# A change to a kernel

A Trainium2 kernel in Tile for eight cores. Each change is traced through the code before it is run; then its result is given, and at the end why.

## The inputs

From the reference program:

~~~python
kernel_name = 'mk_flamingo_gated_d1_seqx_r8_0db9f5'
~~~

The reference program's inputs, by name, type and shape, before any split over the cores:

~~~text
x: bfloat16 [32, 64, 512]
ctx_4096: bfloat16 [32, 64, 512]
g_xattn: bfloat16 [1]
g_ffn: bfloat16 [1]
L0_xattn_Wq: bfloat16 [512, 4096]
L0_xattn_Wk: bfloat16 [512, 512]
L0_xattn_Wv: bfloat16 [512, 512]
L0_xattn_Wo: bfloat16 [4096, 512]
L0_ffn_router_w: bfloat16 [512, 16]
L0_ffn_router_b: bfloat16 [16]
L0_ffn_router_bias: bfloat16 [16]
L0_ffn_ew1: bfloat16 [16, 512, 128]
L0_ffn_eb1: bfloat16 [16, 128]
L0_ffn_ew2: bfloat16 [16, 512, 128]
L0_ffn_eb2: bfloat16 [16, 128]
L0_ffn_ew3: bfloat16 [16, 128, 512]
L0_ffn_eb3: bfloat16 [16, 512]
L0_ffn_sw1: bfloat16 [512, 256]
L0_ffn_sb1: bfloat16 [256]
L0_ffn_sw2: bfloat16 [512, 256]
L0_ffn_sb2: bfloat16 [256]
L0_ffn_sw3: bfloat16 [256, 512]
L0_ffn_sb3: bfloat16 [512]
~~~

## The kernel

This version passes the check below.

~~~python
import math
from concourse import bass, mybir
from concourse.libnrt import (
    PhysicalAddress,
    get_dma_mask_from_physical,
    logical_to_physical_core_id,
)
from concourse.masks import make_identity
BF = mybir.dt.bfloat16
F32 = mybir.dt.float32
ALU = mybir.AluOpType
ACT = mybir.ActivationFunctionType
AX = mybir.AxisListType
D = 512
KT = 4
NB = 4
NG = 4
NH = 8
E = 16
EPS = 1e-5
SCALE = 1.0 / math.sqrt(128.0)
def input_shard_spec():
    ax = ("core_a", "core_b", "hbm")
    return {"x": (ax, None, None), "ctx_4096": (ax, None, None)}
def kernel(tc, ins, outs):
    nc = tc.nc
    ins = {n: v[tuple(slice(None) for _ in v.shape)] for n, v in ins.items()}
    x, ctx = ins["x"], ins["ctx_4096"]
    out = outs[0][:, :, :]
    xf = x.rearrange("(i b) s d -> i (b s) d", i=2)
    cf = ctx.rearrange("(i b) s d -> i (b s) d", i=2)
    outf = out.rearrange("(r i b) s d -> r i (b s) d", r=8, i=2)
    import contextlib
    with contextlib.ExitStack() as st:
        cp = st.enter_context(tc.sbuf_pool(name="const", bufs=1))
        wp = st.enter_context(tc.sbuf_pool(name="work", bufs=3))
        ps = st.enter_context(tc.psum_pool(name="ps", bufs=1))
        ms = st.enter_context(tc.manual_schedule(engines={
            mybir.EngineType.PE, mybir.EngineType.Activation, mybir.EngineType.DVE, mybir.EngineType.SP}))
        nc.scalar.preload_act_table_set("natural_log_exp_and_others")
        ident = cp.tile([128, 128], BF, name="ident")
        make_identity(nc, ident[:])
        eps = cp.tile([128, 1], F32, name="eps")
        nc.vector.memset(eps[:], EPS)
        x_sb = cp.tile([128, 2, D], BF, name="x_sb")
        c_sb = cp.tile([128, 2, D], BF, name="c_sb")
        nc.sync.dma_start(out=x_sb[:, 0, :], in_=xf[0])
        nc.scalar.dma_start(out=x_sb[:, 1, :], in_=xf[1])
        nc.sync.dma_start(out=c_sb[:, 0, :], in_=cf[0])
        nc.scalar.dma_start(out=c_sb[:, 1, :], in_=cf[1])
        wk = cp.tile([128, KT, D], BF, name="wk")
        wv = cp.tile([128, KT, D], BF, name="wv")
        wq_d = ins["L0_xattn_Wq"].rearrange("(p k) n -> p k n", k=KT)
        wo_d = ins["L0_xattn_Wo"].rearrange("(g h p) n -> g p h n", g=NG, p=128)
        wqp = [cp.tile([128, 2, KT, NH * 128], BF, name=f"wq{j}", tag=f"wq{j}") for j in range(2)]
        wq = [wqp[g // 2][:, g % 2] for g in range(NG)]
        wo = [cp.tile([128, NH, D], BF, name=f"wo{g}") for g in range(NG)]
        def load_q(g):
            nc.sync.dma_start(out=wq[g], in_=wq_d[:, :, g * 1024:(g + 1) * 1024])
        def load_o(g):
            nc.sync.dma_start(out=wo[g][:], in_=wo_d[g])
        nc.sync.dma_start(out=wk[:], in_=ins["L0_xattn_Wk"].rearrange("(p k) n -> p k n", k=KT))
        for z in range(2):
            nc.sync.dma_start(out=wq[0][:, :, z * 512:(z + 1) * 512], in_=wq_d[:, :, z * 512:(z + 1) * 512])
        nc.sync.dma_start(out=wv[:], in_=ins["L0_xattn_Wv"].rearrange("(p k) n -> p k n", k=KT))
        for g in range(1, NG):
            load_q(g)
        for g in range(NG):
            load_o(g)
        brow = cp.tile([36, 128], BF, name="brow")
        nc.gpsimd.dma_start(out=brow[0:16, :], in_=ins["L0_ffn_eb1"])
        nc.gpsimd.dma_start(out=brow[16:32, :], in_=ins["L0_ffn_eb2"])
        nc.gpsimd.dma_start(out=brow[32:34, :], in_=ins["L0_ffn_sb1"].rearrange("(a p) -> a p", p=128))
        nc.gpsimd.dma_start(out=brow[34:36, :], in_=ins["L0_ffn_sb2"].rearrange("(a p) -> a p", p=128))
        b3 = cp.tile([17, D], BF, name="b3")
        nc.gpsimd.dma_start(out=b3[0:16, :], in_=ins["L0_ffn_eb3"])
        nc.gpsimd.dma_start(out=b3[16:17, :], in_=ins["L0_ffn_sb3"].unsqueeze(0))
        rw = cp.tile([128, KT, E], BF, name="rw")
        nc.gpsimd.dma_start(out=rw[:], in_=ins["L0_ffn_router_w"].rearrange("(p k) n -> p k n", k=KT))
        rbb = cp.tile([128, 2, E], BF, name="rbb")
        nc.gpsimd.dma_start(out=rbb[:, 0, :], in_=ins["L0_ffn_router_b"].partition_broadcast(128))
        nc.gpsimd.dma_start(out=rbb[:, 1, :], in_=ins["L0_ffn_router_bias"].partition_broadcast(128))
        gg = cp.tile([128, 2], BF, name="gg")
        nc.gpsimd.dma_start(out=gg[:, 0:1], in_=ins["g_xattn"].partition_broadcast(128))
        nc.gpsimd.dma_start(out=gg[:, 1:2], in_=ins["g_ffn"].partition_broadcast(128))
        sw1 = cp.tile([128, KT, 256], BF, name="sw1")
        sw2 = cp.tile([128, KT, 256], BF, name="sw2")
        sw3 = cp.tile([128, 2, D], BF, name="sw3")
        nc.sync.dma_start(out=sw1[:], in_=ins["L0_ffn_sw1"].rearrange("(p k) n -> p k n", k=KT))
        nc.sync.dma_start(out=sw2[:], in_=ins["L0_ffn_sw2"].rearrange("(p k) n -> p k n", k=KT))
        nc.sync.dma_start(out=sw3[:], in_=ins["L0_ffn_sw3"].rearrange("(a p) n -> p a n", p=128))
        ew1, ew2, ew3 = [], [], []
        for q in range(4):
            a = cp.tile([128, 4, KT, 128], BF, name=f"ew1_{q}")
            b = cp.tile([128, 4, KT, 128], BF, name=f"ew2_{q}")
            c = cp.tile([128, 4, D], BF, name=f"ew3_{q}")
            es = slice(4 * q, 4 * q + 4)
            nc.sync.dma_start(out=a[:], in_=ins["L0_ffn_ew1"][es].rearrange("e (p k) n -> p e k n", k=KT))
            nc.sync.dma_start(out=b[:], in_=ins["L0_ffn_ew2"][es].rearrange("e (p k) n -> p e k n", k=KT))
            nc.sync.dma_start(out=c[:], in_=ins["L0_ffn_ew3"][es].rearrange("e p n -> p e n"))
            ew1.append(a); ew2.append(b); ew3.append(c)
        def ln_stats(srcs, tag):
            n = len(srcs)
            mv = wp.tile([128, n, 2], F32, name=f"mv{tag}")
            for i, s in enumerate(srcs):
                stt = wp.tile([128, 6], F32, name=f"bst{tag}{i}", tag="bst")
                nc.vector.bn_stats(out=stt[:], in_=s)
                nc.vector.bn_aggr(out=mv[:, i, :], in_=stt[:])
            return mv
        def ln_rstd(mv, n, tag):
            rs = wp.tile([128, n], F32, name=f"rs{tag}")
            nc.scalar.activation(rs[:], mv[:, :, 1], ACT.Ln, bias=eps[:])
            nc.scalar.activation(rs[:], rs[:], ACT.Exp, scale=-0.5)
            return rs
        def ln_apply(src, dst, mv, rs, i):
            nc.vector.tensor_scalar(out=dst, in0=src, scalar1=mv[:, i, 0:1], scalar2=rs[:, i:i + 1], op0=ALU.subtract, op1=ALU.mult)
        hsT = cp.tile([128, KT, NB, 128], BF, name="hsT")
        def transpose_rows(src):
            pt = ps.tile([128, KT, 128], BF, name="pt", tag="T", bufs=2)
            sv = src.rearrange("p (c k) -> p k c", k=KT)
            for k in range(KT):
                nc.tensor.transpose(pt[:, k, :], sv[:, k, :], ident[:])
            return pt
        mvx = ln_stats([x_sb[:, i, :] for i in range(2)], "a")
        for i in range(2):
            pt = transpose_rows(c_sb[:, i, :])
            nc.scalar.copy(hsT[:, :, 2 * i:2 * i + 2, 0:64], pt[:].rearrange("p k (b s) -> p k b s", b=2))
        rsx = ln_rstd(mvx, 2, "a")
        xns = []
        for i in range(2):
            xn = wp.tile([128, D], BF, name=f"xn{i}", tag="xn", bufs=2)
            ln_apply(x_sb[:, i, :], xn[:], mvx, rsx, i)
            xns.append(xn)
        for i in range(2):
            pt = transpose_rows(xns[i][:])
            (nc.vector.tensor_copy if i == 0 else nc.scalar.copy)(
                hsT[:, :, 2 * i:2 * i + 2, 64:128], pt[:].rearrange("p k (b s) -> p k b s", b=2))
        kT = cp.tile([128, NG, NB, 128], BF, name="kT")
        vv = cp.tile([128, NB, D], BF, name="vv")
        qT = [cp.tile([128, NB, NH, 64], BF, name=f"qT{g}") for g in range(NG)]
        oT = cp.tile([128, NG, NH, 256], BF, name="oT")
        def k_proj(g):
            pk = ps.tile([128, D], F32, name="pk", tag="Q", bufs=2)
            for k in range(KT):
                nc.tensor.matmul(pk[:], wk[:, k, g * 128:(g + 1) * 128], hsT[:, k].rearrange("p b s -> p (b s)"), start=k == 0, stop=k == KT - 1)
            nc.vector.tensor_scalar_mul(kT[:, g].rearrange("p b s -> p (b s)"), pk[:], SCALE)
        def v_proj(b):
            pk = ps.tile([128, D], F32, name="pk", tag="Q", bufs=2)
            for k in range(KT):
                nc.tensor.matmul(pk[:], hsT[:, k, b, :], wv[:, k, :], start=k == 0, stop=k == KT - 1)
            nc.vector.tensor_copy(vv[:, b, :], pk[:])
        def q_proj(g, hp, on_dve=False, t=None):
            bs = slice(0, NB) if t is None else slice(2 * t, 2 * t + 2)
            nb = bs.stop - bs.start
            pq = ps.tile([128, 2, nb, 64], F32, name="pq", tag="Q", bufs=2)
            for hh in range(2):
                h = 2 * hp + hh
                for k in range(KT):
                    nc.tensor.matmul(pq[:, hh], wq[g][:, k, h * 128:(h + 1) * 128], hsT[:, k, bs, 64:128], start=k == 0, stop=k == KT - 1)
            dst = qT[g][:, bs, 2 * hp:2 * hp + 2, :].rearrange("p b h s -> p h b s")
            (nc.vector.tensor_copy if on_dve else nc.scalar.copy)(dst, pq[:])
        po = [ps.tile([128, D], F32, name=f"po{i}", tag="P", bufs=2) for i in range(2)]
        def o_proj(g, t, half):
            for h in range(4 * half, 4 * half + 4):
                nc.tensor.matmul(po[t][:], oT[:, g, h, t * 128:(t + 1) * 128], wo[g][:, h, :], start=g == 0 and h == 0, stop=g == 3 and h == 7)
        def s_stage(g, b):
            s_ps = ps.tile([128, 4, 128], F32, name="s_ps", tag="S", bufs=2)
            for j in range(4):
                nc.tensor.matmul(s_ps[:, j, :], qT[g][:, b, 2 * j:2 * j + 2, :].rearrange("p h s -> p (h s)"), kT[:, g, b, :], start=True, stop=True)
            nm = wp.tile([128, 4], F32, name="nm", tag="nm")
            nc.vector.tensor_reduce(out=nm[:], in_=s_ps[:], axis=AX.X, op=ALU.max, negate=True)
            p_sb = wp.tile([128, 4, 128], BF, name="p_sb", tag="p_sb")
            sm = wp.tile([128, 4], F32, name="sm", tag="sm")
            for j in range(4):
                nc.scalar.activation(p_sb[:, j, :], s_ps[:, j, :], ACT.Exp, bias=nm[:, j:j + 1], scale=1.0, accum_out=sm[:, j:j + 1])
            return p_sb, sm
        def norm_stage(p_sb, sm):
            ri = wp.tile([128, 4], F32, name="ri", tag="ri")
            nc.vector.reciprocal(ri[:], sm[:])
            pn = wp.tile([128, 4, 128], BF, name="pn", tag="pn", bufs=3)
            nc.gpsimd.tensor_mul(pn[:], p_sb[:], ri[:].unsqueeze(2).to_broadcast([128, 4, 128]))
            return pn
        def t_stage(pn):
            t_ps = ps.tile([128, 4, 128], BF, name="t_ps", tag="T", bufs=2)
            for j in range(4):
                nc.tensor.transpose(t_ps[:, j, :], pn[:, j, :], ident[:])
            pT = wp.tile([128, 4, 128], BF, name="pT", tag="pT", bufs=2)
            nc.vector.tensor_copy(pT[:], t_ps[:])
            return pT
        def av_stage(g, b, pT):
            o_ps = ps.tile([128, NH, 64], F32, name="o_ps", tag="T", bufs=2)
            nc.tensor.matmul(o_ps[:].rearrange("p h s -> p (h s)"), vv[:, b, g * 128:(g + 1) * 128], pT[:].rearrange("p j c -> p (j c)"), start=True, stop=True)
            nc.vector.tensor_copy(oT[:, g, :, b * 64:(b + 1) * 64], o_ps[:])
        x1 = cp.tile([128, 2, D], F32, name="x1")
        xT = cp.tile([128, 2, KT, 128], BF, name="xT")
        gT = cp.tile([17, 2, 128], BF, name="gT")
        tg = cp.tile([128, 2], F32, name="tg")
        nc.scalar.activation(tg[:], gg[:], ACT.Exp, scale=2.0)
        nc.vector.tensor_scalar_add(tg[:], tg[:], 1.0)
        nc.vector.reciprocal(tg[:], tg[:])
        nc.vector.tensor_scalar(out=tg[:], in0=tg[:], scalar1=-2.0, scalar2=1.0, op0=ALU.mult, op1=ALU.add)
        tie_i = cp.tile([128, E], mybir.dt.int32, name="tie_i")
        nc.gpsimd.iota(tie_i[:], pattern=[[1, E]], base=0, channel_multiplier=0)
        rbias = cp.tile([128, E], F32, name="rbias")
        nc.vector.tensor_copy(rbias[:], tie_i[:])
        nc.vector.scalar_tensor_tensor(out=rbias[:], in0=rbias[:], scalar=-5e-7, in1=rbb[:, 1, :], op0=ALU.mult, op1=ALU.add)
        g8 = cp.tile([128, 2, 8], F32, name="g8")
        nc.vector.memset(g8[:], -1e30)
        gate = cp.tile([128, 2, E + 1], BF, name="gate")
        nc.vector.memset(gate[:], 1.0)
        def chain(t):
            nc.vector.scalar_tensor_tensor(out=x1[:, t, :], in0=po[t][:], scalar=tg[:, 0:1], in1=x_sb[:, t, :], op0=ALU.mult, op1=ALU.add)
            yield
            mv = ln_stats([x1[:, t, :]], f"b{t}")
            rs = ln_rstd(mv, 1, f"b{t}")
            yield
            xn = wp.tile([128, D], BF, name=f"xm{t}", tag="xn", bufs=2)
            ln_apply(x1[:, t, :], xn[:], mv, rs, 0)
            yield
            pt = transpose_rows(xn[:])
            nc.vector.tensor_copy(xT[:, t], pt[:])
            yield
            lg_ps = ps.tile([128, E], F32, name="lg_ps", tag="T", bufs=2)
            for k in range(KT):
                nc.tensor.matmul(lg_ps[:], xT[:, t, k, :], rw[:, k, :], start=k == 0, stop=k == KT - 1)
            lg = wp.tile([128, E], F32, name="lg", tag="lg")
            nc.vector.tensor_add(lg[:], lg_ps[:], rbb[:, 0, :])
            yield
            nlm = wp.tile([128, 1], F32, name="nlm", tag="nlm")
            nc.vector.tensor_reduce(out=nlm[:], in_=lg[:], axis=AX.X, op=ALU.max, negate=True)
            pe_ = wp.tile([128, E], F32, name="pe_", tag="pe_")
            pse = wp.tile([128, 1], F32, name="pse", tag="pse")
            nc.scalar.activation(pe_[:], lg[:], ACT.Exp, bias=nlm[:], scale=1.0, accum_out=pse[:])
            yield
            pri = wp.tile([128, 1], F32, name="pri", tag="pri")
            nc.vector.reciprocal(pri[:], pse[:])
            yield
            sc = wp.tile([128, E], F32, name="sc", tag="sc")
            nc.vector.scalar_tensor_tensor(out=sc[:], in0=pe_[:], scalar=pri[:], in1=rbias[:], op0=ALU.mult, op1=ALU.add)
            yield
            nc.vector.tensor_reduce(out=g8[:, t, 0:4], in_=sc[:].rearrange("p (a b) -> p a b", b=4), axis=AX.X, op=ALU.max)
            yield
            gs8 = wp.tile([128, 8], F32, name="gs8", tag="gs8")
            nc.vector.max(out=gs8[:], in_=g8[:, t, :])
            yield
            msk = wp.tile([128, 4], F32, name="msk", tag="msk")
            nc.vector.tensor_scalar(out=msk[:], in0=g8[:, t, 0:4], scalar1=gs8[:, 1:2], scalar2=1.0, op0=ALU.is_ge, op1=ALU.subtract)
            yield
            mg = wp.tile([128, E], F32, name="mg", tag="mg")
            nc.vector.scalar_tensor_tensor(
                out=mg[:].rearrange("p (a b) -> p a b", b=4),
                in0=msk[:].unsqueeze(2).to_broadcast([128, 4, 4]), scalar=1e30,
                in1=sc[:].rearrange("p (a b) -> p a b", b=4), op0=ALU.mult, op1=ALU.add)
            yield
            ms8 = wp.tile([128, 8], F32, name="ms8", tag="ms8")
            nc.vector.max(out=ms8[:], in_=mg[:])
            yield
            nc.vector.scalar_tensor_tensor(out=gate[:, t, 0:E], in0=mg[:], scalar=ms8[:, 1:2], in1=sc[:], op0=ALU.is_ge, op1=ALU.mult)
            yield
            gate_T(t)
            yield
        def gate_T(t):
            gT_ps = ps.tile([17, 128], BF, name="gT_ps", tag="T", bufs=2)
            nc.tensor.transpose(gT_ps[:], gate[:, t, :], ident[:])
            nc.vector.tensor_copy(gT[:, t, :], gT_ps[:])
        bT = cp.tile([128, 36], F32, name="bT")
        nh = [0]
        def hidden(t, w1, w2, b1, b2):
            nh[0] += 1
            hp = ps.tile([128, 2, 128], F32, name="hp", tag="QT"[nh[0] // 2 % 2], bufs=2)
            for j, w in enumerate((w1, w2)):
                for k in range(KT):
                    nc.tensor.matmul(hp[:, j, :], w(k), xT[:, t, k, :], start=k == 0, stop=k == KT - 1)
            sl = wp.tile([128, 128], BF, name="sl", tag="sl")
            nc.scalar.activation(sl[:], hp[:, 0, :], ACT.Silu, bias=b1)
            hh = wp.tile([128, 128], BF, name="hh", tag="hh", bufs=4)
            nc.vector.scalar_tensor_tensor(out=hh[:], in0=hp[:, 1, :], scalar=b2, in1=sl[:], op0=ALU.add, op1=ALU.mult)
            return hh
        def shared_hidden(t, a):
            cs = slice(a * 128, a * 128 + 128)
            return hidden(t, lambda k: sw1[:, k, cs], lambda k: sw2[:, k, cs], bT[:, 32 + a:33 + a], bT[:, 34 + a:35 + a])
        def expert_hidden(t, e):
            q, r = divmod(e, 4)
            return hidden(t, lambda k: ew1[q][:, r, k, :], lambda k: ew2[q][:, r, k, :], bT[:, e:e + 1], bT[:, 16 + e:17 + e])
        y = [None, None]
        def down(t, h, w3, first=False):
            nc.tensor.matmul(y[t][:], h, w3, start=first, stop=False)
        def gate_bc(t, q):
            gp = ps.tile([128, 4, 128], F32, name="gp", tag="S", bufs=2)
            for z in range(4):
                e = 4 * q + z
                nc.tensor.matmul(gp[:, z, :], gate[:, t, e:e + 1].to_broadcast([128, 128]), ident[:], start=True, stop=True)
            return gp
        res = [cp.tile([128, D], BF, name=f"res{t}") for t in range(2)]
        rv = [cp.tile([128, 8, D], BF, name=f"rv{t}", tag=f"wq{t}") for t in range(2)]
        ccs = []
        def moe(t, sh, side=iter(())):
            y[t] = ps.tile([128, D], F32, name=f"y{t}", tag="P", bufs=2)
            pend = [(h[:], sw3[:, a, :]) for a, h in enumerate(sh)]
            nd = 0
            for e in range(E):
                q, r = divmod(e, 4)
                if r == 0:
                    gp = gate_bc(t, q)
                hh = expert_hidden(t, e)
                hg = wp.tile([128, 128], BF, name="hg", tag="hg", bufs=4)
                nc.vector.tensor_mul(hg[:], hh[:], gp[:, r, :])
                pend.append((hg[:], ew3[q][:, r, :]))
                if len(pend) > 2:
                    down(t, *pend.pop(0), first=nd == 0)
                    nd += 1
                for _ in range(2):
                    next(side, None)
            for p in pend:
                down(t, *p)
            nc.tensor.matmul(y[t][:], gT[:, t, :], b3[:], start=False, stop=True)
            nc.vector.scalar_tensor_tensor(out=res[t][:], in0=y[t][:], scalar=tg[:, 1:2], in1=x1[:, t, :], op0=ALU.mult, op1=ALU.add)
            nc.sync.dma_start(out=outf[0, t], in_=res[t][:])
            if t == 0:
                ccs.append(st.enter_context(tc.collective(
                    replica_groups=[list(range(8))], shared_outs=[r[:] for r in rv], sems=2)))
            cc = ccs[0]
            for arm in tc.SwitchCoreId([mybir.EngineType.Pool, mybir.EngineType.SP]):
                rank = arm.logical % 8
                if rank == 0:
                    if t == 0:
                        cc.wait_entry_barrier(synchronizes=[r[:] for r in rv])
                    cc.wait_inc(cc.sems[t], 7 * 8, acquire=[rv[t][:]])
                    nc.sync.dma_start(out=outf[1:8, t].rearrange("r p d -> p r d"), in_=rv[t][:, 1:8, :])
                else:
                    src = arm.pa.phys
                    dst = logical_to_physical_core_id(arm.logical - rank, arm.node_id_4, trn_type="TRN2")
                    mask = get_dma_mask_from_physical(src, dst)
                    pa = PhysicalAddress.from_phys(dst)
                    es = [e for e in range(16) if mask >> e & 1][:8]
                    m = sum(1 << e for e in es)
                    cc.remote_dma(rv[t][:, rank, :], res[t][:], remote_sem=cc.sems[t], pid=pa.pnc, routing_id=pa.rid, dma_engine_mask=m)
        def O(g, t):
            return [lambda h=h: o_proj(g, t, h) for h in range(2)]
        def Q(g, ps_, t=None):
            return [lambda p=p: q_proj(g, p, t=t) for p in ps_]
        def V(*bs):
            return [lambda b=b: v_proj(b) for b in bs]
        units = [(g, 2 * t + b) for t in range(2) for g in range(NG) for b in range(2)]
        fills = [
            V(0) + Q(1, (0, 1)), V(1) + Q(1, (2, 3)),
            Q(2, (0, 1)), Q(2, (2, 3)),
            Q(3, (0, 1), 0) + O(0, 0)[:1], Q(3, (2, 3), 0) + O(0, 0)[1:],
            O(1, 0), V(2, 3),
            O(2, 0), Q(3, (0,), 1),
            O(3, 0), Q(3, (1, 2), 1),
            O(0, 1)[:1], Q(3, (3,), 1) + O(0, 1)[1:],
            O(1, 1)[:1], O(1, 1)[1:],
        ]
        for g in range(NG):
            k_proj(g)
        for hp in range(4):
            q_proj(0, hp, hp % 2 == 1)
        pns = {}
        side = chain(0)
        for u, (g, b) in enumerate(units):
            fill = fills[u]
            def pump(n):
                if u >= 11:
                    for _ in range(n):
                        next(side, None)
            sp = s_stage(g, b)
            pump(1)
            half = len(fill) // 2
            for f in fill[:half]:
                f()
            if u >= 2:
                pT = t_stage(pns[u - 2])
            pump(1)
            for f in fill[half:]:
                f()
            pump(1)
            if u >= 2:
                av_stage(*units[u - 2], pT)
            pns[u] = norm_stage(*sp)
            pump(1)
        w2, w3 = O(2, 1), O(3, 1)
        for z, u in enumerate((14, 15)):
            pT = t_stage(pns[u])
            w2[z]()
            av_stage(*units[u], pT)
        bT_ps = ps.tile([128, 36], BF, name="bT_ps", tag="T", bufs=2)
        nc.tensor.transpose(bT_ps[:], brow[:], ident[0:36, 0:36])
        nc.vector.tensor_copy(bT[:], bT_ps[:])
        for _ in side:
            pass
        for f in w3:
            f()
        side = chain(1)
        next(side)
        next(side)
        sh0 = [shared_hidden(0, a) for a in range(2)]
        moe(0, sh0, side)
        for _ in side:
            pass
        sh1 = [shared_hidden(1, a) for a in range(2)]
        moe(1, sh1)
~~~

## The check

Each version is built for the chip and then run in the instruction-level simulator with its race detector on. The run must end, and the outputs must be finite and agree with the reference within bounds. A version can fail by a data race, a semaphore race, a deadlock, NaN or inf, wrong values, a read of memory that it has not written, or a refusal by the build. The simulator fills memory that was never written with NaN and refuses most reads of bytes that still belong to an earlier tile. Tile gives a tile its slot at its first write; tiles of one tag take their slots in the order in which the code first writes them, while other ready work may be reordered; a deadlock over slots is found when the kernel is built.

## Change 1, to the kernel above

~~~diff
--- before.py
+++ after.py
@@ -36,12 +36,17 @@
         wp = st.enter_context(tc.sbuf_pool(name="work", bufs=3))
         ps = st.enter_context(tc.psum_pool(name="ps", bufs=1))
         ms = st.enter_context(tc.manual_schedule(engines={
-            mybir.EngineType.PE, mybir.EngineType.Activation, mybir.EngineType.DVE, mybir.EngineType.SP}))
+            mybir.EngineType.PE, mybir.EngineType.Activation, mybir.EngineType.DVE, mybir.EngineType.SP, mybir.EngineType.Pool}))
         nc.scalar.preload_act_table_set("natural_log_exp_and_others")
         ident = cp.tile([128, 128], BF, name="ident")
         make_identity(nc, ident[:])
         eps = cp.tile([128, 1], F32, name="eps")
         nc.vector.memset(eps[:], EPS)
+        warm = cp.tile([128, D], BF, name="warm")
+        nc.vector.memset(warm[:], 0.0)
+        wps = ps.tile([128, D], F32, name="wps", tag="S", bufs=2)
+        for _ in range(11):
+            nc.tensor.matmul(wps[:], warm[:, 0:128], warm[:], start=True, stop=True)
         x_sb = cp.tile([128, 2, D], BF, name="x_sb")
         c_sb = cp.tile([128, 2, D], BF, name="c_sb")
         nc.sync.dma_start(out=x_sb[:, 0, :], in_=xf[0])
@@ -122,10 +127,13 @@
                 nc.tensor.transpose(pt[:, k, :], sv[:, k, :], ident[:])
             return pt
         mvx = ln_stats([x_sb[:, i, :] for i in range(2)], "a")
+        rsx = None
         for i in range(2):
             pt = transpose_rows(c_sb[:, i, :])
-            nc.scalar.copy(hsT[:, :, 2 * i:2 * i + 2, 0:64], pt[:].rearrange("p k (b s) -> p k b s", b=2))
-        rsx = ln_rstd(mvx, 2, "a")
+            (nc.scalar.copy if i == 0 else nc.vector.tensor_copy)(
+                hsT[:, :, 2 * i:2 * i + 2, 0:64], pt[:].rearrange("p k (b s) -> p k b s", b=2))
+            if i == 0:
+                rsx = ln_rstd(mvx, 2, "a")
         xns = []
         for i in range(2):
             xn = wp.tile([128, D], BF, name=f"xn{i}", tag="xn", bufs=2)
@@ -187,27 +195,28 @@
             pT = wp.tile([128, 4, 128], BF, name="pT", tag="pT", bufs=2)
             nc.vector.tensor_copy(pT[:], t_ps[:])
             return pT
-        def av_stage(g, b, pT):
+        def av_stage(g, b, pT, on_act=False):
             o_ps = ps.tile([128, NH, 64], F32, name="o_ps", tag="T", bufs=2)
             nc.tensor.matmul(o_ps[:].rearrange("p h s -> p (h s)"), vv[:, b, g * 128:(g + 1) * 128], pT[:].rearrange("p j c -> p (j c)"), start=True, stop=True)
-            nc.vector.tensor_copy(oT[:, g, :, b * 64:(b + 1) * 64], o_ps[:])
+            (nc.scalar.copy if on_act else nc.vector.tensor_copy)(oT[:, g, :, b * 64:(b + 1) * 64], o_ps[:])
         x1 = cp.tile([128, 2, D], F32, name="x1")
         xT = cp.tile([128, 2, KT, 128], BF, name="xT")
         gT = cp.tile([17, 2, 128], BF, name="gT")
         tg = cp.tile([128, 2], F32, name="tg")
-        nc.scalar.activation(tg[:], gg[:], ACT.Exp, scale=2.0)
-        nc.vector.tensor_scalar_add(tg[:], tg[:], 1.0)
-        nc.vector.reciprocal(tg[:], tg[:])
-        nc.vector.tensor_scalar(out=tg[:], in0=tg[:], scalar1=-2.0, scalar2=1.0, op0=ALU.mult, op1=ALU.add)
         tie_i = cp.tile([128, E], mybir.dt.int32, name="tie_i")
-        nc.gpsimd.iota(tie_i[:], pattern=[[1, E]], base=0, channel_multiplier=0)
         rbias = cp.tile([128, E], F32, name="rbias")
-        nc.vector.tensor_copy(rbias[:], tie_i[:])
-        nc.vector.scalar_tensor_tensor(out=rbias[:], in0=rbias[:], scalar=-5e-7, in1=rbb[:, 1, :], op0=ALU.mult, op1=ALU.add)
         g8 = cp.tile([128, 2, 8], F32, name="g8")
-        nc.vector.memset(g8[:], -1e30)
         gate = cp.tile([128, 2, E + 1], BF, name="gate")
-        nc.vector.memset(gate[:], 1.0)
+        def gates():
+            nc.scalar.activation(tg[:], gg[:], ACT.Exp, scale=2.0)
+            nc.vector.tensor_scalar_add(tg[:], tg[:], 1.0)
+            nc.vector.reciprocal(tg[:], tg[:])
+            nc.vector.tensor_scalar(out=tg[:], in0=tg[:], scalar1=-2.0, scalar2=1.0, op0=ALU.mult, op1=ALU.add)
+            nc.gpsimd.iota(tie_i[:], pattern=[[1, E]], base=0, channel_multiplier=0)
+            nc.vector.tensor_copy(rbias[:], tie_i[:])
+            nc.vector.scalar_tensor_tensor(out=rbias[:], in0=rbias[:], scalar=-5e-7, in1=rbb[:, 1, :], op0=ALU.mult, op1=ALU.add)
+            nc.vector.memset(g8[:], -1e30)
+            nc.vector.memset(gate[:], 1.0)
         def chain(t):
             nc.vector.scalar_tensor_tensor(out=x1[:, t, :], in0=po[t][:], scalar=tg[:, 0:1], in1=x_sb[:, t, :], op0=ALU.mult, op1=ALU.add)
             yield
@@ -256,8 +265,6 @@
             nc.vector.max(out=ms8[:], in_=mg[:])
             yield
             nc.vector.scalar_tensor_tensor(out=gate[:, t, 0:E], in0=mg[:], scalar=ms8[:, 1:2], in1=sc[:], op0=ALU.is_ge, op1=ALU.mult)
-            yield
-            gate_T(t)
             yield
         def gate_T(t):
             gT_ps = ps.tile([17, 128], BF, name="gT_ps", tag="T", bufs=2)
@@ -273,7 +280,7 @@
                     nc.tensor.matmul(hp[:, j, :], w(k), xT[:, t, k, :], start=k == 0, stop=k == KT - 1)
             sl = wp.tile([128, 128], BF, name="sl", tag="sl")
             nc.scalar.activation(sl[:], hp[:, 0, :], ACT.Silu, bias=b1)
-            hh = wp.tile([128, 128], BF, name="hh", tag="hh", bufs=4)
+            hh = wp.tile([128, 128], BF, name="hh", tag="hh", bufs=6)
             nc.vector.scalar_tensor_tensor(out=hh[:], in0=hp[:, 1, :], scalar=b2, in1=sl[:], op0=ALU.add, op1=ALU.mult)
             return hh
         def shared_hidden(t, a):
@@ -294,25 +301,41 @@
         res = [cp.tile([128, D], BF, name=f"res{t}") for t in range(2)]
         rv = [cp.tile([128, 8, D], BF, name=f"rv{t}", tag=f"wq{t}") for t in range(2)]
         ccs = []
-        def moe(t, sh, side=iter(())):
+        def moe(t, items, acts):
             y[t] = ps.tile([128, D], F32, name=f"y{t}", tag="P", bufs=2)
-            pend = [(h[:], sw3[:, a, :]) for a, h in enumerate(sh)]
+            pend = []
+            gps = {}
             nd = 0
-            for e in range(E):
-                q, r = divmod(e, 4)
-                if r == 0:
-                    gp = gate_bc(t, q)
-                hh = expert_hidden(t, e)
-                hg = wp.tile([128, 128], BF, name="hg", tag="hg", bufs=4)
-                nc.vector.tensor_mul(hg[:], hh[:], gp[:, r, :])
-                pend.append((hg[:], ew3[q][:, r, :]))
-                if len(pend) > 2:
-                    down(t, *pend.pop(0), first=nd == 0)
+            def flush():
+                nonlocal nd
+                h, w3, gi = pend.pop(0)
+                if gi is not None:
+                    q, r = divmod(gi, 4)
+                    if q not in gps:
+                        gps[q] = gate_bc(t, q)
+                    hg = wp.tile([128, 128], BF, name="hg", tag="hg", bufs=4)
+                    nc.vector.tensor_mul(hg[:], h, gps[q][:, r, :])
+                    h = hg[:]
+                late.append((h, w3))
+                while len(late) > 1:
+                    down(t, *late.pop(0), first=nd == 0)
                     nd += 1
-                for _ in range(2):
-                    next(side, None)
-            for p in pend:
-                down(t, *p)
+            late = []
+            for n, (kind, i) in enumerate(items):
+                if kind == "s":
+                    pend.append((shared_hidden(t, i)[:], sw3[:, i, :], None))
+                else:
+                    q, r = divmod(i, 4)
+                    pend.append((expert_hidden(t, i)[:], ew3[q][:, r, :], i))
+                acts(n)
+                while len(pend) > (LAG if n >= LAG else 9):
+                    flush()
+            while pend:
+                flush()
+            gate_T(t)
+            yield
+            while late:
+                down(t, *late.pop(0))
             nc.tensor.matmul(y[t][:], gT[:, t, :], b3[:], start=False, stop=True)
             nc.vector.scalar_tensor_tensor(out=res[t][:], in0=y[t][:], scalar=tg[:, 1:2], in1=x1[:, t, :], op0=ALU.mult, op1=ALU.add)
             nc.sync.dma_start(out=outf[0, t], in_=res[t][:])
@@ -335,6 +358,7 @@
                     es = [e for e in range(16) if mask >> e & 1][:8]
                     m = sum(1 << e for e in es)
                     cc.remote_dma(rv[t][:, rank, :], res[t][:], remote_sem=cc.sems[t], pid=pa.pnc, routing_id=pa.rid, dma_engine_mask=m)
+            yield
         def O(g, t):
             return [lambda h=h: o_proj(g, t, h) for h in range(2)]
         def Q(g, ps_, t=None):
@@ -343,60 +367,72 @@
             return [lambda b=b: v_proj(b) for b in bs]
         units = [(g, 2 * t + b) for t in range(2) for g in range(NG) for b in range(2)]
         fills = [
-            V(0) + Q(1, (0, 1)), V(1) + Q(1, (2, 3)),
-            Q(2, (0, 1)), Q(2, (2, 3)),
-            Q(3, (0, 1), 0) + O(0, 0)[:1], Q(3, (2, 3), 0) + O(0, 0)[1:],
-            O(1, 0), V(2, 3),
-            O(2, 0), Q(3, (0,), 1),
-            O(3, 0), Q(3, (1, 2), 1),
-            O(0, 1)[:1], Q(3, (3,), 1) + O(0, 1)[1:],
-            O(1, 1)[:1], O(1, 1)[1:],
+            (Q(1, (1, 2)), V(0)), (Q(1, (3,)), Q(2, (0,)) + V(1)),
+            (Q(2, (1,)), Q(2, (2,))), (Q(2, (3,)), Q(3, (0, 1), 0)),
+            (Q(3, (2, 3), 0), O(0, 0)[:1]), ([], O(0, 0)[1:]),
+            ([], O(1, 0)), (V(2), Q(3, (0,), 1)),
+            ([], O(2, 0)), (V(3), Q(3, (1, 2), 1)),
+            ([], O(3, 0)), (Q(3, (3,), 1), []),
+            ([], O(0, 1)[:1]), ([], O(0, 1)[1:]),
+            ([], O(1, 1)[:1]), ([], O(1, 1)[1:]),
         ]
         for g in range(NG):
             k_proj(g)
         for hp in range(4):
             q_proj(0, hp, hp % 2 == 1)
+        q_proj(1, 0)
         pns = {}
         side = chain(0)
         for u, (g, b) in enumerate(units):
-            fill = fills[u]
+            pre, post = fills[u]
             def pump(n):
                 if u >= 11:
                     for _ in range(n):
                         next(side, None)
             sp = s_stage(g, b)
-            pump(1)
-            half = len(fill) // 2
-            for f in fill[:half]:
+            for f in pre:
                 f()
             if u >= 2:
                 pT = t_stage(pns[u - 2])
-            pump(1)
-            for f in fill[half:]:
+            pump(2)
+            for f in post:
                 f()
-            pump(1)
             if u >= 2:
-                av_stage(*units[u - 2], pT)
+                av_stage(*units[u - 2], pT, on_act=u >= 8)
             pns[u] = norm_stage(*sp)
-            pump(1)
+            pump(2)
+            if u == 8:
+                gates()
+                bT_ps = ps.tile([128, 36], BF, name="bT_ps", tag="T", bufs=2)
+                nc.tensor.transpose(bT_ps[:], brow[:], ident[0:36, 0:36])
+                nc.vector.tensor_copy(bT[:], bT_ps[:])
         w2, w3 = O(2, 1), O(3, 1)
         for z, u in enumerate((14, 15)):
             pT = t_stage(pns[u])
             w2[z]()
             av_stage(*units[u], pT)
-        bT_ps = ps.tile([128, 36], BF, name="bT_ps", tag="T", bufs=2)
-        nc.tensor.transpose(bT_ps[:], brow[:], ident[0:36, 0:36])
-        nc.vector.tensor_copy(bT[:], bT_ps[:])
         for _ in side:
             pass
-        for f in w3:
-            f()
-        side = chain(1)
-        next(side)
-        next(side)
-        sh0 = [shared_hidden(0, a) for a in range(2)]
-        moe(0, sh0, side)
-        for _ in side:
+        side1 = chain(1)
+        def acts0(n):
+            if n in (2, 3):
+                w3[n - 2]()
+            if n == 3:
+                next(side1)
+            if 4 <= n <= 8:
+                next(side1)
+            if n > 8:
+                next(side1, None)
+                next(side1, None)
+        LAG = 4
+        items = [("s", 0), ("s", 1)] + [("e", e) for e in range(E)]
+        m0 = moe(0, items, acts0)
+        next(m0)
+        items1 = [("e", e) for e in range(E)] + [("s", 0), ("s", 1)]
+        def acts1(n):
+            if n == 2:
+                for _ in m0:
+                    pass
+        LAG = 2
+        for _ in moe(1, items1, acts1):
             pass
-        sh1 = [shared_hidden(1, a) for a in range(2)]
-        moe(1, sh1)
~~~

### Trace

1. Hunks in order.
 - Pool joins `manual_schedule`.
 - `warm` (1 KiB per partition) and `wps` (tag S) are added, with 11 matmuls.
 - The `hsT` copy for i=1 moves to VectorE, and `ln_rstd` moves into the loop.
 - `av_stage` gains `on_act`.
 - The `tg`, `rbias`, `g8` and `gate` set-up goes into `gates()`.
 - `gate_T` leaves `chain`.
 - `hh` goes from 4 to 6 slots.
 - `moe` becomes a generator with `pend`, `late` and `LAG`.
 - `fills` becomes pairs, `gates()` and the `bT` transpose move to u=8, and `w3` and `chain(1)` run inside `acts0`. The tail of `m0` runs inside `acts1`.

2. Space. Growth is 1024 (`warm`) + 512 (`hh`). The const pool in bytes:
 - wq 32768, wo 32768, experts 49152, qT 16384, oT 16384.
 - wk, wv, hsT, kT, vv and x1 at 4096 each = 24576.
 - x_sb, c_sb, sw1, sw2, sw3, xT and the res pair at 2048 each = 16384.
 - warm 1024, b3 1024, and about 1640 of small tiles.
 - Sum: about 192,100, taking the small tiles generously.

 The work pool is xn 2048, pT 2048, p_sb 3072, pn 3072, sl 768, hh 1536, hg 1024 and about 2300 of small tiles, about 15,900. The total is near 208,000 against the about 208 KiB that the Trainium skill's SBUF page gives as usable. To check the closeness, the small const tiles are ident 256, eps 4, brow 256, rw 128, rbb 64, gg 4, gT 512, tg 8, tie_i, rbias and g8 192, gate 68 and bT 144, which is 1636. With 32-byte padding they add under 200. It fits by about 4.8 KB.

3. PSUM. The tags are T, Q, P and S, 2 slots each, one bank per tile, so 8 banks. `wps` is 512 fp32, one bank, in tag S. It adds no slot.

4. Warm matmuls. `nc.vector.memset(warm[:], 0.0)` writes all 512 columns before the matmuls read them. Each matmul has `start=True`, so stale bits do not matter. `wps` has no reader; could its slot stay held? Its accessors are the 11 matmuls only, and they precede every `s_ps` on PE. u=0 takes the other slot, and u=1 takes the one `wps` leaves. Closed.

5. `hsT` and `rsx`. `mvx` is complete before the loop. `eps` is written before `ACT.Ln` reads it. The i=1 copy reads a bf16 PSUM tile with VectorE and writes SBUF, which is legal. All four quarters of `hsT` are still written before `k_proj`.

6. Query order in `fills`. Does any `s_stage` read an unwritten `qT`?
 - u=2 is (1,0). Pair 0 comes from `q_proj(1, 0)`, pairs 1 and 2 from u=0, pair 3 from u=1 `pre`.
 - u=4 is (2,0). Pairs 0, 1, 2 and 3 come at u=1 post, u=2 pre, u=2 post and u=3 pre.
 - u=6 is (3,0). The t=0 halves come at u=3 post and u=4 pre.
 - u=14 is (3,2). The t=1 halves come at u=7, 9, 9 and 11.

 Every pair precedes its reader.

7. Values and output projection. `av_stage` for unit u-2 runs at u. vv[0] is read from u=2 and written at u=0; vv[1] is written at u=1 and read at u=3; vv[2] is written at u=7 and read at u=10; vv[3] is written at u=9 and read at u=11.
 O(0,0) at u=4 and 5 needs units 0 and 1, done at u=2 and 3. O(1,0) at u=6 needs units done at u=4 and 5. O(2,0) at u=8 needs u=6 and 7. O(3,0) at u=10 needs u=8 and 9.
 O(0,1) at u=12 needs units 8 and 9, done at u=10 and 11. O(1,1) at u=14 needs u=12 and 13. O(2,1) and O(3,1) follow the loop and the tail: `w3` runs in `acts0` at n=2 and 3, after units 14 and 15. The first matmul of each group carries `start`, and (3,t) h=7 is last.

8. Moved set-up. `gates()` runs at the end of u=8. The first reader is `chain(0)`, pumped from u=11 and after O(3,0). `iota` sits on Pool behind `norm_stage` of u=8, whose inputs are issued earlier on ScalarE and VectorE. The VectorE copy from `tie_i` therefore waits on finished prerequisites, and no cycle arises. `bT` is written at u=8 and first read in `hidden`. `gate` is set to 1.0 before `chain` overwrites columns 0 to 15, so column 16 keeps its one.

9. `chain` counts. It now has 14 yields: x1, rstd, apply, xT, lg, Exp, pri, sc, g8, gs8, msk, mg, ms8, gate. `chain(0)` gets 4 pumps at each of u=11 to 15, 20 in all, and a drain afterwards. `chain(1)` gets 1 at n=3 (after both `w3` halves, so `po[1]` is complete), 5 at n=4 to 8, and 2 each at n=9 to 17. The bare `next` calls number 6, under 14, so `StopIteration` is not raised. `chain(1)` ends before `moe(1)`, which reads `xT[:, 1]` and `gate[:, 1]`.

10. `moe(0)` by hand, LAG=4. Up to n=3, `pend` holds 4.
 - n=4: 5 entries; s0 goes to `late`.
 - n=5: s1 goes to `late`, and s0 goes down with `first` true since nd=0.
 - n=6: e0 calls `gate_bc(0, 0)`, and s1 goes down.

 Slots of `hh`: at n=5 tiles 0 to 5 fill six. At n=6 tile 6 takes tile 0's slot, whose reader `down` was issued at n=5. Tile 7 takes tile 1's, read by the `down` at n=6. With 4 slots this would have locked; 6 suffices. A middle trip (n=10) keeps 4 pending and one `hg` late. At n=17 the loop drains, leaving e15 in `late`.

11. `gps` slots. gp q=2 needs q=0's slot, whose last reader is e3's `tensor_mul`, issued earlier on VectorE. That `tensor_mul` has one PSUM and one SBUF input, within the PSUM page's limit for VectorE.

12. P slots: first writes go po0, po1, y0, y1. y0's first `down` (n=5) follows `chain(0)`'s read of po0. y1's first `down` is at n=3 of `moe(1)`, after `chain(1)` read po1. Could reordering y0's tail conflict? It ends at n=2, inside `acts1`, before that.

13. Generator scope. `LAG` is a cell of `kernel`, so setting it to 2 before `moe(1)` cannot affect `m0`, which is past its loop. `late` is bound before `flush` is first called, and `nonlocal nd` names `moe`'s own variable. `gate_T(t)` comes before the b3 matmul that reads `gT`. `moe(1)` with LAG=2 starts with e0, whose `down` has nd=0. s0 and s1 at the end leave through `late`.

14. T-tag tiles (`pt`, `t_ps`, `bT_ps`, `lg_ps`, `hp`, `gT_ps`, `o_ps`) all have their readers written right after their writers, so a later first write never waits on a reader behind it on the same queue. `o_ps` read by `nc.scalar.copy` is legal for PSUM.

15. Pool in program order. Its sequence is identity, loads, 16 `tensor_mul`, `iota`, then the collective blocks. Rank 0's wait for t=0 needs only other ranks' `res[0]`, produced without any later Pool or SP work of rank 0 beyond readiness. The t=1 block uses `cc.sems[1]`, a separate semaphore, with the count 56 unchanged. `moe(1)` itself issues no Pool work before its own block. The `rv` slots reuse `wq`, whose last read is Q(3,(3,),1) at u=11, long before. The internals of the entry barrier are not printed.

16. Weighing. The riskiest access is the deferred `hh` of s0 and s1 held in `late`; `bufs=6` together with `while len(late) > 1` closes it. SBUF margin and the collective under an ordered Pool queue remain slight doubts. No fault was found, so the forecast is that the version passes.

Verdict before the run: it passes the check (chance of passing: 85 in 100).

### Result

The version passed the check.

## Why change 1 passed

A near version read memory that it had not written, or went out of bounds:

~~~text
concourse.bass_interp.WorkerFailure: Worker process crashed during simulation: 1 (exit code 1), 2 (exit code 1), 3 (exit code 1), 4 (exit code 1), 5 (exit code 1), 6 (exit code 1), 7 (exit code 1), 8 (exit code 1)
Worker 1 raised RuntimeError: Attempt to read data for sbuf tensor oT_243 (id: 52) accessed memory that's partially uninitialized
(The other workers' errors are in this exception's `raised`, and on stderr.)
~~~

From that version to this one:

~~~diff
--- before.py
+++ after.py
@@ -370,7 +370,7 @@
             (Q(1, (1, 2)), V(0)), (Q(1, (3,)), Q(2, (0,)) + V(1)),
             (Q(2, (1,)), Q(2, (2,))), (Q(2, (3,)), Q(3, (0, 1), 0)),
-            (Q(3, (2, 3), 0), O(0, 0)[:1]), ([], O(0, 0)[1:] + O(1, 0)[:1]),
-            (V(2), O(1, 0)[1:]), (V(3), Q(3, (0,), 1)),
-            ([], O(2, 0)), (Q(3, (1,), 1), Q(3, (2,), 1)),
+            (Q(3, (2, 3), 0), O(0, 0)[:1]), ([], O(0, 0)[1:]),
+            ([], O(1, 0)), (V(2), Q(3, (0,), 1)),
+            ([], O(2, 0)), (V(3), Q(3, (1, 2), 1)),
             ([], O(3, 0)), (Q(3, (3,), 1), []),
             ([], O(0, 1)[:1]), ([], O(0, 1)[1:]),
~~~

The schedule is fragile where an output-projection fill meets the attention unit it consumes. In one trip of the loop, `for f in post: f()` runs before `av_stage(*units[u - 2], pT, on_act=u >= 8)`. A fill at trip u may therefore use only units up to u-3.

`o_proj(1, 0, half)` reads `oT[:, 1, h, 0:128]`, which units 2 and 3 write at the ends of u=4 and u=5. The passing line `([], O(1, 0)), (V(2), Q(3, (0,), 1))` puts it in `post` of u=6, after both.

The near version put `O(1, 0)[:1]` in `post` of u=5. Unit 3 had not yet written columns 64 to 127 of group 1, while unit 2 had filled columns 0 to 63. That fits "sbuf tensor oT_243" being "partially uninitialized". The message does not name the matmul, but this is the only moved read of `oT` that precedes its writer: `O(1, 0)[1:]` at u=6 is safe. The moves of `V(2)`, `V(3)` and `Q` are also in time in both versions.

The deciding rule comes from the code's order: a read written before its producer has nothing to wait for.

On a chip. No chip run of this version is shown, and a pass in the simulator leaves that open.

The trace in hindsight. Step 7 decided it: it checked each `O` fill against the trips that write its units, including O(1,0) at u=6 against u=4 and 5. Its sentence that O(2,1) follows "the loop and the tail" is false: `w2[z]()` runs inside the tail, before that turn's `av_stage`. That is safe, because O(2,1) needs only units 12 and 13, done at u=14 and 15.

Step 2 is false: "2048 each = 16384" covers seven items, 14336, so "about 192,100" becomes about 190,050 and the spare space is about 2 KB larger.

Step 15 is false: "16 `tensor_mul`, `iota`". `gates()` runs at u=8, so Pool runs nine `tensor_mul`, then `iota`, then seven more.

The pass, which includes the build, settles the doubts on space and on the collective under Pool's written order for this check. Step 15 left the entry barrier's internals open. Step 16 ranked the `hh` slots riskiest; the near run failed in the fill placement instead.

To carry over. When fills are moved in a software-pipelined loop, place each reader against the exact point inside the trip where its producer writes, not merely the trip number: here a `post` fill runs before that trip's `av_stage`.
